# A change to a kernel

A Trainium2 kernel in raw Bass. Each change is traced through the code before it is run; then its result is given, and at the end why.

## The inputs

From the reference program:

~~~python
kernel_name = 'mk_gnn_preln_d2_gnn_r32_a006a5'
~~~

The reference program's inputs, by name, type and shape:

~~~text
x: float32 [3125, 64]
src: int32 [103125]
dst: int32 [103125]
edge_attr_32: float32 [103125, 32]
L0_gnn_W_att: float32 [4, 64, 64]
L0_gnn_a_src: float32 [4, 64]
L0_gnn_a_dst: float32 [4, 64]
L0_gnn_W_g: float32 [64, 64]
L0_gnn_b_g: float32 [64]
L0_gnn_W_w: float32 [128, 64]
L0_gnn_b_w: float32 [64]
L1_gnn_W1: float32 [5, 64, 128]
L1_gnn_b1: float32 [5, 128]
L1_gnn_W2: float32 [5, 128, 64]
L1_gnn_b2: float32 [5, 64]
L1_gnn_We1: float32 [5, 32, 64]
L1_gnn_be1: float32 [5, 64]
L1_gnn_We2: float32 [5, 64, 64]
L1_gnn_be2: float32 [5, 64]
L1_gnn_res_w: float32 [5]
L1_gnn_dot_scale: float32 [5]
L1_gnn_ln_g: float32 [5, 64]
L1_gnn_ln_b: float32 [5, 64]
~~~

## The kernel

This version passes the check below. Parts that the changes do not touch are left out, as marked.

~~~python
from contextlib import ExitStack
import numpy as np
import concourse.bass as bass
from concourse import mybir
from concourse.alu_op_type import AluOpType as ALU
ACT = mybir.ActivationFunctionType
AX = mybir.AxisListType
F32 = mybir.dt.float32
BF16 = mybir.dt.bfloat16
F16 = mybir.dt.float16
I32 = mybir.dt.int32
P = 128
N, F, E, ED = 3125, 64, 103125, 32
H, L = 4, 5
F2 = 2 * F
K = 8
SL = 4
T = -(-E // (P * K)) * K
EP = P * T
CH = T // K
LOOPS = CH // SL - 1
FULL = LOOPS * SL
LAST = E - (P - 1) * T
ON_ACT = 4
KPE = (2, 3)
KMAX = max(KPE)
WIDE = sum(KPE) * P
PE_COLS = CH * KMAX
PIECES = 4
NJ = 25
NJA = 20
HOT = 2 * NJA * WIDE // 2
PAIRS = (5 * CH + 1) // 2
LH = 1
K1 = 2
T0 = T // 2
NQ = N // NJ
GJ = 5
NG = NJ // GJ
W1R = F + H
W2R = 2 * F + 1
WH = F + 1
WG = F + H * WH
BIG = 1.0e38
MID = N // 2
NEG = 0.2
LEAK = 0.1
EPS = 1e-5
# ... lines 49 to 51 left out
CN = C_B1 + 1
CE = P
CW = CN + CE
CE1 = 2 * P
class Steps:
    def __init__(self, eng, sem, base=0):
        self.eng, self.sem, self.base, self.n = eng, sem, base, 0
    def done(self, ins):
        self.n += 1
        ins.then_inc(self.sem, 1)
        return self.n
    def wait(self, n):
        self.eng.wait_ge(self.sem, self.base + n)
    def then(self, ins):
        self.wait(self.done(ins))
def build(nc, x, src, dst, attr, W_att, a_src, a_dst, W_g, b_g, W_w, b_w, W1, b1, W2, b2, We1, be1, We2, be2,
          res_w, dot_scale, ln_g, ln_b, out):
    ctx = ExitStack()
    with ctx:
        def sb(name, shape, dt=F32):
            return ctx.enter_context(nc.sbuf_tensor(name, shape, dt))
        def sem(name):
            return ctx.enter_context(nc.semaphore(name))
        def dram(name, shape, dt=F32):
            return nc.dram_tensor(name, shape, dt, kind="Internal").ap()
# ... lines 77 to 90 left out
        mask = sb("mask", [P, T])
# ... lines 92 to 137 left out
        msg2 = stage[:, 0:2 * K * WG].rearrange("p (b k w) -> p b k w", b=2, k=K)
        run2 = stage[:, 2 * K * WG:].rearrange("p (b k w) -> p b k w", b=2, k=K)
# ... lines 140 to 142 left out
        after = 2 * K * WG
# ... lines 144 to 148 left out
        be1_c = sb("be1_c", [P, L])
# ... lines 150 to 165 left out
        used = [HOT - NJ * WG]
        def part(width):
            used[0] += width
            return stage[:, used[0] - width:used[0]]
# ... lines 170 to 237 left out
        psum = ctx.enter_context(nc.psum_tensor("psum", [P, 8, 512], F32))
# ... lines 239 to 262 left out
        hopcopy, msg_steps, gat_steps = sem("hopcopy"), sem("msg_steps"), sem("gat_steps")
# ... lines 264 to 274 left out
        at_ps, at_sb, ya_ps, ya_sb, e_ready, edge_steps = (sem(n) for n in (
            "at_ps", "at_sb", "ya_ps", "ya_sb", "e_ready", "edge_steps"))
# ... lines 277 to 294 left out
        def chunk_rows(rows, c, width):
            return rows[0:EP, :].rearrange("(p t) w -> p t w", p=P)[:, bass.ds(c * K, K), 0:width]
        def uses(s, n=SL):
            return len(range(s, CH, n))
        def node_rows(table):
            return table.rearrange("(q j) w -> q j w", j=NJ)
        def hot_at(pair, j):
            b = pair % 2
            return hot_a[:, b, j, :] if j < NJA else hot_b[b][:, j - NJA, :]
        def msgg(n):
            return psum[:, n % 2, :].rearrange("p (f k) -> p f k", k=K)
        def found(n):
            b = n % 2
            return psum[:, 4 + b:6 + b, :].rearrange("p b n -> p (b n)").rearrange("p (m n) -> p m n", n=2 * P)[:, 0:KPE[b], 0:3 * F]
        def found1(c):
            return psum[:, 3 + 3 * (c % 2), 0:K1 * 3 * W1R].rearrange("p (m n) -> p m n", n=3 * W1R)
        def halves(g):
            return (g + 1) * LH if g < CH else CH * LH + (g - CH + 1) * (L - LH)
        def ya(n):
            return psum[:, n % 3 if n < CH * LH else (n - CH * LH) % (L - LH), :]
        def nth(g, i):
            return halves(g - 1) + i
        def pass_of(g):
            return (0, g, attr_nat, attr_c, act_ring1[:, g % 2], e1_hop, 0, LH) if g < CH else \
                (1, g - CH, attr2_nat, attr2_c, act_ring2[:, (g - CH) % 2], e1_gat, LH, L - LH)
        def tail_at(g):
            return psum[0:NQ, (4, 5, 6, 1, 4)[g], 0:GJ * F]
        def sum_done(n):
            return 5 * n + 1
        def msg_done(n):
            return 5 * n + 2
        def carry_done(n):
            return 5 * n + 3
        def run_done(n):
            return 5 * n + 5
        def grp(g):
            return slice(g * GJ, (g + 1) * GJ)
        block = ctx.enter_context(nc.Block())
        @block.sync
        def _(sp):
            sp.dma_start(xin[:, :, :], x.rearrange("(q j) f -> q j f", j=NJ)).then_inc(x_in, 16)
            sp.dma_start(watt[:, :, :], W_att.rearrange("h i o -> i h o")).then_inc(att_in, 16)
            with nc.allow_non_contiguous_dma(reason="two vectors of 256 elements"):
                sp.dma_start(avec[:, 0, :], a_src.rearrange("h o -> o h")).then_inc(att_in, 16)
                sp.dma_start(avec[:, 1, :], a_dst.rearrange("h o -> o h")).then_inc(att_in, 16)
            sp.wait_ge(pads_set, 3)
            for to, of in ((src_i, src), (dst_i, dst)):
                sp.dma_start(to[0:P - 1, :], of[0:(P - 1) * T].rearrange("(p t) -> p t", p=P - 1))\
                    .then_inc(edges_in, 16)
                sp.dma_start(to[P - 1:P, 0:LAST], of[(P - 1) * T:E].rearrange("(p t) -> p t", p=1))\
                    .then_inc(edges_in, 16)
            with nc.allow_non_contiguous_dma(reason="first edge of each row"):
                sp.dma_start(next_i[0:P - 2, :], dst[T:(P - 1) * T].rearrange("(p t) -> p t", t=T)[:, 0:1]).then_inc(edges_in, 16)
                sp.dma_start(next_i[P - 2:P - 1, :], dst[(P - 1) * T:(P - 1) * T + 1].rearrange("(p t) -> p t", p=1))\
# ... lines 349 to 360 left out
            for a in range(2):
                sp.dma_start(half[:, a, :], zeros[:, :]).then_inc(ed_zeroed, 16)
            for rows, width in ((rows1, F), (rows2, WG), (rowsg, F)):
                sp.dma_start(rows[EP:EP + 1, :], zeros[0:1, 0:width]).then_inc(ed_zeroed, 16)
# ... lines 365 to 385 left out
            with nc.allow_non_contiguous_dma(reason="bias vectors"):
# ... lines 387 to 391 left out
                for q in range(2):
                    sp.dma_start(be1_c[q * F:(q + 1) * F, :], be1.rearrange("l d -> d l")).then_inc(e1_in, 16)
            def store_acts(g):
                a, c, _, _, ring, _, l0, layers = pass_of(g)
                for i in range(layers):
                    sp.wait_ge(ya_sb, nth(g, i) + 1)
                    sp.dma_start(acts[l0 + i, c, :, :], ring[:, i, :]).then_inc(act_out[a][c % 2], 16)
            def load_nat(g):
                _, c, nat, _, _, _, _, _ = pass_of(g)
                b = g % 2
                to = nat[:, b, :].rearrange("p (k d) -> p k d", d=ED)
                if g >= 2:
                    sp.wait_ge(at_ps, g - 1)
                most = attr[0:(P - 1) * T, :].rearrange("(p t) d -> p t d", p=P - 1)[:, c * K:(c + 1) * K, :]
                for lo, hi in ((0, P - 16), (P - 16, P - 1)):
                    sp.dma_start(to[lo:hi, :, :], most[lo:hi, :, :]).then_inc(nat_in[b], 16)
                last_rows = attr_last[c * K:(c + 1) * K, :].rearrange("(p k) d -> p k d", p=1)
                sp.dma_start(to[P - 1:P, :, :], last_rows).then_inc(nat_in[b], 16)
            def load_cols1(pair):
                if pair >= 2:
                    sp.wait_ge(hot1_done, pair - 1)
                for d in range(2):
                    at = (2 * pair + d) % CH * KMAX
                    of = pe_src[at + KMAX - K1:at + KMAX, :].rearrange("m e -> (m e)")
                    sp.dma_start(src_row1[:, pair % 2, d * K1 * P:(d + 1) * K1 * P], of.partition_broadcast(NQ))\
                        .then_inc(src1_in[pair % 2], 16)
            sp.wait_ge(pe_src_out, 48)
# ... lines 419 to 425 left out
            for c in range(CH):
                if c % 2 == 0 and c + 4 <= CH:
                    load_cols1((c + 4) // 2)
                if c + 2 < CH:
# ... lines 430 to 432 left out
                sp.dma_start(chunk_rows(rows1, c, F), run1[:, c % SL, :, :]).then_inc(rows1_out[c % SL], 16)
            load_nat(CH)
            load_nat(CH + 1)
            for g in range(NG):
                sp.wait_ge(t2_ready, g + 1)
                if g == 0:
                    sp.wait_ge(t2h_ready, 1)
                sp.dma_start(node_rows(table2)[:, grp(g), :], t2[:, grp(g), :]).then_inc(t2_out, 16)
            sp.wait_ge(ed_scattered, NJ * 16)
            sp.wait_ge(cross_sb, NJ)
            sp.dma_start(sm_a, ed_edges[0:EP, :].rearrange("(p t) h -> p t h", p=P)).then_inc(edx_in, 16)
            load_nat(CH + 2)
            store_acts(CH)
            for c in range(CH):
                if c + 3 < CH:
                    load_nat(CH + c + 3)
                if c + 1 < CH:
                    store_acts(CH + c + 1)
                sp.wait_ge(gat_steps, (c + 3) * K)
                sp.dma_start(chunk_rows(rows2, c, WG), run2[:, c % 2, :, :]).then_inc(rows2_out[c % 2], 16)
            sp.wait_ge(zero_set, 1)
            loads = [(pack[0:F, :, C_W1:C_W1 + F2], W1.rearrange("l d m -> d l m")),
                     (pack[F:P, :, C_W1:C_W1 + F2], W1.rearrange("l d m -> d l m")),
                     (pack[:, :, C_W2:C_W2 + F], W2.rearrange("l m d -> m l d")),
                     (pack[:, :, C_B1], b1.rearrange("l m -> m l"))]
            for q in range(2):
                loads.append((pack[q * F:(q + 1) * F, :, CN + q * F:CN + (q + 1) * F], We2.rearrange("l d e -> d l e")))
            assert len(loads) == N_PACK
            with nc.allow_non_contiguous_dma(reason="bias vectors"):
                for to, of in loads:
                    sp.dma_start(to, of).then_inc(pack_in, 16)
            def load_edges(l, c):
                n = l * CH + c
                s = n % SL
                if n >= SL:
                    sp.wait_ge(e_ready, n - SL + 1)
                sp.dma_start(act_in[:, s, :], acts[l, c, :, :]).then_inc(act_ready[s], 16)
                if n % 2 == 0:
                    if n >= SL:
                        sp.wait_ge(hot_done, n // 2 - 1)
                    for d in range(2):
                        at = (n + d) % CH * KMAX
                        of = pe_src[at + KMAX - KPE[d]:at + KMAX, :].rearrange("m e -> (m e)")
                        sp.dma_start(src_row[:, n // 2 % 2, d * KPE[0] * P:(d * KPE[0] + KPE[d]) * P],
                                     of.partition_broadcast(NQ)).then_inc(src_in[n // 2 % 2], 16)
            def store_g(l, c):
                n = l * CH + c
                sp.wait_ge(rows_ready, n + 1)
                sp.dma_start(chunk_rows(rowsg, c, F), run1[:, n % SL, :, :]).then_inc(rowsg_out[n % SL], 16)
            def store_table(l):
                for g in range(NG):
                    sp.wait_ge(h_sb, l * NG + (g + 1))
                    sp.dma_start(node_rows(tableh)[:, grp(g), :], hsb[:, grp(g), :]).then_inc(table_out, 16)
            for a, layers in ((0, LH), (1, L - LH)):
                for b in range(2):
                    sp.wait_ge(act_out[a][b], 16 * layers * uses(b, 2))
            sp.wait_ge(pe_src_out, 48)
            sp.wait_ge(x_ready, NG)
# ... lines 491 to 506 left out
        def _(pool):
            def settle():
                pool.sem_inc(passed[0], 1)
# ... lines 510 to 530 left out
            pool.iota(node_id[:, :], [[1, NJ]], base=-MID, channel_multiplier=NJ,
                      allow_small_or_imprecise_dtypes=True).then_inc(node_id_set, 1)
            pool.iota(q_row[:, :], [[NJ, NQ]], base=0, channel_multiplier=0,
                      allow_small_or_imprecise_dtypes=True).then_inc(consts_set, 1)
            pool.iota(j_row[:, :], [[1, NJ]], base=0, channel_multiplier=0,
                      allow_small_or_imprecise_dtypes=True).then_inc(consts_set, 1)
            pool.iota(dst16[:, T:T + 1], [[0, 1]], base=0, channel_multiplier=1,
                      allow_small_or_imprecise_dtypes=True).then_inc(consts_set, 1)
            pool.iota(bound[:, :], [[T, P]], base=T, channel_multiplier=0,
                      allow_small_or_imprecise_dtypes=True).then_inc(consts_set, 1)
            pool.iota(spare[:, :], [[1, NJ]], base=EP, channel_multiplier=NJ,
                      allow_small_or_imprecise_dtypes=True).then_inc(consts_set, 1)
            pool.memset(ones[:, :], 1.0).then_inc(consts_set, 1)
            pool.memset(t2[:, :, 2 * F:], 1.0).then_inc(consts_set, 1)
            pool.memset(run1[:, SL - 1, K - 1, :], 0.0).then_inc(consts_set, 1)
            pool.memset(run2[:, 1, K - 1, :], 0.0).then_inc(consts_set, 1)
            pool.memset(be_rows[:, :, :], 0.0).then_inc(consts_set, 1)
            pool.memset(ones16[:, :], 1.0).then_inc(consts_set, 1)
            pool.memset(last_i[:, :], EP).then_inc(consts_set, 1)
            pool.iota(slot_i[:, :], [[1, NJ]], base=EP, channel_multiplier=NJ).then_inc(consts_set, 1)
            def gather_chunk(c, s, table, ring, ready, cols):
                for k in range(cols):
                    pool.indirect_dma_start(ring[:, s, k, :], None, table,
                                            bass.IndirectOffsetOnAxis(ap=src_i[:, c * K + k:c * K + k + 1], axis=0))\
                        .then_inc(ready[s], 16)
            def gather_nodes(rows, to, arrived):
                for j in range(NJ):
                    pool.indirect_dma_start(to[:, j, :], None, rows,
                                            bass.IndirectOffsetOnAxis(ap=last_i[:, j:j + 1], axis=0))\
                        .then_inc(arrived[j // GJ], 16)
# ... lines 561 to 581 left out
            pool.indirect_dma_start(ed0[:, :], None, ed_nodes,
                                    bass.IndirectOffsetOnAxis(ap=dst_i[:, 0:1], axis=0)).then_inc(ed0_in, 16)
            pool.wait_ge(t2_out, NG * 16)
            settle()
# ... lines 586 to 593 left out
            for b in range(2):
                pool.wait_ge(act_out[1][b], 16 * (L - LH) * uses(b, 2))
            settle()
            gather_nodes(rows2, agg2_all, agg_in)
# ... lines 598 to 612 left out
        def es_group(act, copy, g):
            act.wait_ge(h0_T, g + 1)
            copy(hT[:, :, :], psum[0:F, 2:4, :].rearrange("p b n -> p (b n)")[:, 0:GJ * P]
                 .rearrange("p (k n) -> p k n", n=P)[:, :, 0:NQ]).then_inc(h0_Tsb, 1)
            act.wait_ge(es_ps, g + 1)
            scores = psum[0:NQ, 1, 64:64 + GJ * 2 * H].rearrange("q (k h) -> q k h", k=GJ)
            copy(t1[:, grp(g), F:F + H], scores[:, :, 0:H]).then_inc(es_sb, 1)
            copy(ed_sb[:, grp(g), :], scores[:, :, H:2 * H]).then_inc(es_sb, 1)
        @block.scalar
        def _(act):
            copy = nc.scalar.copy
            def settle():
                act.sem_inc(passed[2], 1)
            def ln_sqrt(g):
                return nc.scalar.activation(st_std[:, g % 2, :], st_var[:, g % 2, :], ACT.Sqrt, scale=1.0 / F, bias=eps_f[:, 0:1])
            act.wait_ge(early_set, 2)
            for g in range(NG):
# ... lines 630 to 636 left out
                if g == NG - 1:
                    act.wait_ge(src_T_ps, 1)
                    copy(src_T[:, 0:2, :], psum[:, 6, 0:2 * P].rearrange("p (i e) -> p i e", i=2))
                    copy(src_T[0:PE_COLS - 2 * P, 2, :], psum[0:PE_COLS - 2 * P, 6, 2 * P:3 * P]).then_inc(src_T_sb, 1)
                es_group(act, copy, g)
            copy(t2[:, :, F:2 * F], t1[:, :, 0:F]).then_inc(t2h_ready, 1)
            act.wait_ge(weights_in, N_WEIGHTS * 16)
            act.wait_ge(consts_set, N_CONSTS)
            def copy_attr(g):
                _, _, _, to, _, _, _, _ = pass_of(g)
                act.wait_ge(at_ps, g + 1)
                if g >= 2:
                    act.wait_ge(ya_ps, halves(g - 2))
                    settle()
                copy(to[:, g % 2, :], psum[:, 4 + g % 2, 0:2 * P]).then_inc(at_sb, 1)
            def leaked(g):
                a, c, _, _, ring, _, l0, layers = pass_of(g)
                for i in range(layers):
                    act.wait_ge(ya_ps, nth(g, i) + 1)
                    if c >= 2:
                        act.wait_ge(act_out[a][c % 2], 16 * layers * (c // 2))
                        settle()
                    nc.scalar.activation(ring[:, i, :], ya(nth(g, i)), ACT.Identity,
                                         bias=be_leak[:, l0 + i:l0 + i + 1], scale=LEAK).then_inc(ya_z, 1)
            act.wait_ge(e1_in, 160)
            nc.scalar.mul(be_leak[:, :], be1_c[:, :], LEAK).then_inc(be_leak_set, 1)
            act.wait_ge(be_leak_set, 1)
            copy_attr(0)
            for c in range(CH):
                if c + 1 < CH:
                    copy_attr(c + 1)
                leaked(c)
                act.wait_ge(g1_ready[c % SL], 16 * (K - K1) * (c // SL + 1))
                act.wait_ge(sum1_done, c + 1)
                settle()
                copy(es_w[:, c * K:(c + 1) * K, :], gather1[:, c % SL, :, F:F + H]).then_inc(es_done, 1)
            for j in range(NJ):
                act.wait_ge(cross_T, j + 1)
                copy(cross[:, j, :], psum[:, 2 + j % 2, 0:NQ]).then_inc(cross_sb, 1)
            copy_attr(CH)
            act.wait_ge(wgT_ps, 1)
            copy(wgT[:, :], psum[0:F, 6, 0:F]).then_inc(wgT_sb, 1)
            act.wait_ge(fold_ps, 1)
            nc.scalar.mul(fold[:, 0:2, :], psum[:, 7, 0:2 * F].rearrange("p (c f) -> p c f", c=2), 1.0 / H).then_inc(fold_sb, 1)
            copy(fold[0:F, 2, :], psum[0:F, 7, 2 * F:3 * F]).then_inc(fold_sb, 1)
            copy(fold_b[:, :], psum[0:1, 7, 3 * F:4 * F]).then_inc(fold_sb, 1)
            act.wait_ge(w_arg, 1)
            nc.scalar.activation(es_w[:, :, :], es_w[:, :, :], ACT.Exp).then_inc(w_ready, 1)
            def messages(c, s, n):
                act.wait_ge(g2_ready[s], n * (16 * K))
                act.wait_ge(gat_steps, (c + 1) * K)
                settle()
                for k in range(ON_ACT):
                    for h in range(H):
                        weight = es_w[:, bass.ds(c * K + k, 1), h]
                        nc.scalar.activation(msg2[:, s % 2, k, F + h * WH:F + (h + 1) * WH], gather2[:, s, k, F:W2R],
                                             ACT.Copy, scale=weight)
                copy(msg2[:, s % 2, :, 0:F], gather2[:, s, :, 0:F]).then_inc(hopcopy, 1)
                if c + 2 < CH:
                    copy_attr(CH + c + 2)
                if c + 1 < CH:
                    leaked(CH + c + 1)
            copy_attr(CH + 1)
            leaked(CH)
            act.wait_ge(w_ready, 1)
            for i in range(LOOPS):
                for s in range(SL):
                    messages(i * SL + s, s, i + 1)
            for c in range(FULL, CH):
                messages(c, c % SL, c // SL + 1)
            for j in range(NJ):
                act.wait_ge(aT_ps, j + 1)
                copy(aT[:, j % 2, 0:2, :], psum[:, 5 + j % 2, 0:2 * P].rearrange("p (c q) -> p c q", c=2)[:, :, 0:NQ])
                copy(aT[0:F, j % 2, 2, :], psum[0:F, 5 + j % 2, 2 * P:2 * P + NQ]).then_inc(aT_sb, 1)
                if j >= GJ and j % GJ == 3:
                    act.wait_ge(ln_var, NG + j // GJ)
                    ln_sqrt(j // GJ - 1).then_inc(ln_std, 1)
            def node_weights(l):
                copy(cur_n[:, :], pack[:, bass.ds(l, 1), 0:CN].rearrange("p a c -> p (a c)")).then_inc(cur_n_ready, 1)
            def edge_weights(l):
                copy(cur[:, :], pack[:, bass.ds(l, 1), CN:].rearrange("p a c -> p (a c)")).then_inc(cur_ready, 1)
                copy(cur_be[:, :], be_parts[:, bass.ds(l, 1), :].rearrange("p a f -> p (a f)")).then_inc(cur_ready, 1)
            def copy_xT(l, g):
                act.wait_ge(xT_ps, l * NG + (g + 1))
                copy(xT[:, 0:2, :], psum[:, 0, 0:2 * P].rearrange("p (m n) -> p m n", n=P)[:, :, 0:NQ])
                copy(xT[0:F, 2, :], psum[0:F, 0, 2 * P:2 * P + NQ]).then_inc(xT_sb, 1)
            def biased(l, g):
                act.wait_ge(y_ps, l * NG + (g + 1))
                b = g % 2 if l == 0 else 0
                for u in range(2):
                    of = psum[:, 2 + 3 * b + u, 0:(3 - u) * P].rearrange("p (m n) -> p m n", n=P)[:, :, 0:NQ]
                    ins = nc.scalar.activation(z2[b][:, u::2, :], of, ACT.Identity, bias=cur_n[:, C_B1:C_B1 + 1])
                ins.then_inc(z_sb, 1)
            def edge_acts(l):
                def spread_mask(c):
                    n = l * CH + c
                    if n >= 2:
                        act.wait_ge(edge_steps, run_done(n - 2))
                    of = mask[:, c * K + 1:(c + 1) * K].unsqueeze(1).to_broadcast([P, F, K - 1])
                    copy(mask_x[:, n % 2, :, 1:K], of).then_inc(mask_set, 1)
                def by_rows(c):
                    n = l * CH + c
                    s = n % SL
                    act.wait_ge(edge_steps, run_done(n))
                    if n >= SL:
                        act.wait_ge(rowsg_out[s], 16 * (n // SL))
                        settle()
                    copy(run1[:, s, :, :], run_t[:, n % 2, :, :].rearrange("p f k -> p k f")).then_inc(rows_ready, 1)
# ... lines 745 to 786 left out
        def _(pe):
            mm = nc.tensor.matmul
            def settle():
                pe.sem_inc(passed[1], 1)
# ... lines 791 to 801 left out
            def transpose_group(x_tile, bank, signal):
                for k in range(GJ):
                    ins = nc.tensor.transpose(psum[0:F, bank + k // 4, (k % 4) * P:(k % 4) * P + NQ],
                                              x_tile[:, k, :], ident[0:NQ, 0:NQ])
                ins.then_inc(signal, 1)
# ... lines 807 to 809 left out
            for g in range(NG):
# ... lines 811 to 819 left out
                for k in range(GJ):
                    ins = mm(psum[0:NQ, 1, 64 + k * 2 * H:64 + (k + 1) * 2 * H], hT[:, k, :], vvec[:, :],
                             start=True, stop=True)
                ins.then_inc(es_ps, 1)
                if g + 1 < NG:
# ... lines 825 to 827 left out
            for a in range(2):
                ins = mm(psum[:, 0, a * P:(a + 1) * P], ones[:, :], diag[:, a, :], start=True, stop=True)
            ins.then_inc(bc_ready, 1)
            def rows_of(i):
                j, a = i // 2, i % 2
                pe.wait_ge(row_hot_set, j + 1)
                if i:
                    pe.wait_ge(counted, i)
                mm(psum[0:NQ, 7, 0:T0 + a], row_hot[:, j % 2, :], dst16[:, a * T0:(a + 1) * T0 + a], start=True, stop=True)\
                    .then_inc(count_ps, 1)
            def transpose_attr(g):
                _, _, nat, _, _, _, _, _ = pass_of(g)
                b = g % 2
                pe.wait_ge(nat_in[b], 48 * (g // 2 + 1))
                if g >= 2:
                    pe.wait_ge(at_sb, g - 1)
                settle()
                for u in range(2):
                    ins = nc.tensor.transpose(psum[:, 4 + b, u * P:(u + 1) * P], nat[:, b, u * P:(u + 1) * P], ident[:, :])
                ins.then_inc(at_ps, 1)
            def first_halves(g):
                _, _, _, of, _, e1, _, layers = pass_of(g)
                pe.wait_ge(at_sb, g + 1)
                settle()
                for i in range(layers):
                    n = nth(g, i)
                    ahead = 3 if n < CH * LH else L - LH
                    if n >= ahead:
                        pe.wait_ge(ya_sb, n - ahead + 1)
                        settle()
                    for u in range(2):
                        ins = mm(ya(n)[:, u * 2 * P:(u + 1) * 2 * P], e1[:, i, u * P:(u + 1) * P], of[:, g % 2, :],
                                 start=True, stop=True)
                    ins.then_inc(ya_ps, 1)
            def look_up1(c):
                pe.wait_ge(hot1_done, c // 2 + 1)
                if c >= 2:
                    pe.wait_ge(sum1_done, c - 1)
                settle()
                for m in range(K1):
                    at = (c % 2 * K1 + m) * P
                    for j in range(NJ):
                        ins = mm(found1(c)[:, m, :], hot1[c // 2 % 2 * NJ + j][:, at:at + P],
                                 parts1[:, j, :, :].rearrange("q a w -> q (a w)"), start=(j == 0), stop=(j == NJ - 1))
                ins.then_inc(found1_ps, 1)
            pe.wait_ge(bc_used, 2)
            pe.wait_ge(e1_in, 160)
            pe.wait_ge(src_T_sb, 1)
            pe.wait_ge(parts1_ready, NG)
            transpose_attr(0)
            look_up1(0)
            for c in range(CH):
                if c + 1 < CH:
# ... lines 881 to 886 left out
                elif c == 2 * NJ + 1:
                    pe.wait_ge(incl_ready, 1)
                    mm(psum[0:NQ, 7, 0:1], shift[0:NQ, 0:NQ], incl[:, NJ - 1:NJ], start=True, stop=True).then_inc(before_ps, 1)
            pe.wait_ge(at_sb, CH)
            pe.wait_ge(ya_sb, CH * LH)
            pe.wait_ge(crossq_ready, 1)
            for j in range(NJ):
# ... lines 894 to 896 left out
            def tails_group(g, tail, ready, used, base):
                if g == NG - 1:
                    pe.wait_ge(used, base + 1)
                    settle()
                for k in range(GJ):
                    ins = mm(tail_at(g)[:, k * F:(k + 1) * F], cross[:, g * GJ + k, :], tail, start=True, stop=True)
                ins.then_inc(ready, 1)
            def tails(tail, ready, used, base):
                for g in range(NG):
                    tails_group(g, tail, ready, used, base)
            for a in range(2):
                pe.wait_ge(diag4_ready, a + 1)
                mm(psum[:, a, :], ones[:, :], diag4[:, :, :].rearrange("p h n -> p (h n)"),
                   start=True, stop=True).then_inc(bc4_ready, 1)
            pe.wait_ge(cross_sb, NJ)
            pe.wait_ge(hop_steps, CH * K)
# ... lines 913 to 915 left out
            pe.wait_ge(c1_used, NG)
            transpose_attr(CH)
            pe.wait_ge(weights_in, N_WEIGHTS * 16)
            nc.tensor.transpose(psum[0:F, 6, 0:F], wg_sb[:, :], ident[0:F, 0:F]).then_inc(wgT_ps, 1)
            for c in range(2):
                mm(psum[:, 7, c * F:(c + 1) * F], wattT[:, 2 * c:2 * c + 2, :].rearrange("o h i -> o (h i)"), ww_sb[:, 0, :],
                   start=True, stop=True)
            mm(psum[0:1, 7, 3 * F:4 * F], ones[0:1, 0:1], bw_row[0:1, :], start=True, stop=False)
            mm(psum[0:1, 7, 3 * F:4 * F], bg_col[:, :], ww_sb[:, 1, :], start=False, stop=True)
            pe.wait_ge(wgT_sb, 1)
            mm(psum[0:F, 7, 2 * F:3 * F], wgT[:, :], ww_sb[:, 1, :], start=True, stop=True).then_inc(fold_ps, 1)
            pe.wait_ge(w_arg, 1)
            for c in range(CH):
                if c + 1 < CH:
                    transpose_attr(CH + c + 1)
                first_halves(CH + c)
            pe.wait_ge(ya_sb, halves(2 * CH - 1))
            pe.wait_ge(at_sb, 2 * CH)
            pe.wait_ge(gat_steps, (CH + 2) * K)
            settle()
            pe.wait_ge(fold_sb, 3)
            mm(psum[0:NQ, 7, 0:F], ones[0:1, 0:NQ], fold_b[0:1, :], start=True, stop=True).then_inc(fold_ps, 1)
            tail2 = run2[:, (CH - 1) % 2, K - 1, :]
            def tails2(g):
                if g:
                    pe.wait_ge(c2_used, g)
                for k in range(GJ):
                    ins = mm(psum[0:NQ, k, 0:WG], cross[:, g * GJ + k, :], tail2, start=True, stop=True)
                ins.then_inc(c2_ready, 1)
            tails2(0)
            for i in range(NJ + 1):
                if i < NJ:
                    if i % GJ == 0:
                        if i // GJ + 1 < NG:
                            tails2(i // GJ + 1)
                        pe.wait_ge(cat2_ready, i // GJ + 1)
                    if i >= 2:
                        pe.wait_ge(aT_sb, i - 1)
                    for c in range(3):
                        w = P if c < 2 else F
                        ins = nc.tensor.transpose(psum[0:w, 5 + i % 2, c * P:c * P + NQ],
                                                  cat2[:, i // GJ % 2, i % GJ, c * P:c * P + w], ident[0:NQ, 0:NQ])
                    ins.then_inc(aT_ps, 1)
                if i:
                    j = i - 1
                    g, k = j // GJ, j % GJ
                    if k == 0:
                        pe.wait_ge(fold_sb, 4)
                    if k == 0 and g:
                        pe.wait_ge(x1_used, g)
                    o = psum[0:NQ, 7, k * F:(k + 1) * F]
                    pe.wait_ge(aT_sb, j + 1)
                    for c in range(3):
                        w = P if c < 2 else F
                        ins = mm(o, aT[0:w, j % 2, c, :], fold[0:w, c, :], start=(c == 0), stop=(c == 2))
                    if k == GJ - 1:
                        ins.then_inc(x1_ps, 1)
            def transpose_x(l, g):
                pe.wait_ge(x_ready, l * NG + (g + 1))
                settle()
                for m in range(3):
                    of = xg[:, g * GJ + 2 * m:min(g * GJ + 2 * m + 2, (g + 1) * GJ), :].rearrange("q k f -> q (k f)")
                    w = of.shape[-1]
                    ins = nc.tensor.transpose(psum[0:w, 0, m * P:m * P + NQ], of, ident[0:NQ, 0:NQ])
                ins.then_inc(xT_ps, 1)
            def first_product(l, g, banks):
                pe.wait_ge(xT_sb, l * NG + (g + 1))
                settle()
                for k in range(GJ):
                    half = slice(k % 2 * F, k % 2 * F + F)
                    ins = mm(psum[:, banks + k % 2, k // 2 * P:k // 2 * P + NQ], cur_n[half, C_W1:C_W1 + F2], xT[half, k // 2, :],
                             start=True, stop=True)
                ins.then_inc(y_ps, 1)
            def second_product(l, g, of):
                pe.wait_ge(y_sb, l * NG + (g + 1))
                if g:
                    pe.wait_ge(h_sb, l * NG + g)
                settle()
                for k in range(GJ):
                    ins = mm(psum[0:NQ, 7, k * F:(k + 1) * F], of[:, k, :], cur_n[:, C_W2:C_W2 + F], start=True, stop=True)
                ins.then_inc(h_ps, 1)
            def node_mlp_first():
                pe.wait_ge(cur_n_ready, 1)
                settle()
                pe.wait_ge(x1_used, NG)
                transpose_x(0, 0)
                for g in range(NG + 1):
                    if g < NG:
                        first_product(0, g, 2 + g % 2 * 3)
                    if g + 1 < NG:
                        transpose_x(0, g + 1)
                    if g:
                        second_product(0, g - 1, yp2[(g - 1) % 2])
            def node_mlp(l, tail):
                pe.wait_ge(cur_n_ready, l + 1)
                settle()
                for g in range(NG):
                    transpose_x(l, g)
                    first_product(l, g, 2)
                    if g == 0:
                        tails_group(NG - 1, tail, cg_ready, cg_used, (l - 1) * NG)
                    second_product(l, g, yp)
# ... lines 1018 to 1054 left out
            def tail_g(l):
                return run1[:, (l * CH + CH - 1) % SL, K - 1, :]
# ... lines 1057 to 1065 left out
        def _(dve):
# ... lines 1067 to 1070 left out
            def per_node(v, g, width=F):
                return v[:, grp(g)].unsqueeze(2).to_broadcast([NQ, GJ, width])
            def centred(xs, g):
                return stt(cen[:, g % 2, :, :], xs, float(F), st_sum[:, g % 2, :].unsqueeze(2).to_broadcast([NQ, GJ, F]),
                           ALU.mult, ALU.subtract)
            def square_sum(st, n, g):
                st.wait(n)
                st.then(tt(sq[:, :, :], cen[:, g % 2, :, :], cen[:, g % 2, :, :], ALU.mult))
                nc.vector.tensor_reduce(st_var[:, g % 2, :], sq[:, :, :], AX.X, ALU.add).then_inc(ln_var, 1)
            def norm_relu(st, xs, g, to, n_std, signal):
                front, back = g < NG, g > 0
# ... lines 1082 to 1106 left out
            st.done(nc.vector.memset(pen[:, T:T + 1], -BIG))
            st.then(tt(mask[:, 1:T], dst_f[:, 1:T], dst_f[:, 0:T - 1], ALU.is_equal))
            st.done(ts(pen[:, 0:T], mask[:, :], 1.0, BIG, ALU.subtract, ALU.mult))
            st.done(ts(pen_first[:, :], dst_f[:, :], dst_f[:, 0:1], 1.0, ALU.is_equal, ALU.subtract))
            st.then(ts(pen_last[:, :], dst_f[:, :], dst_f[:, T - 1:T], 1.0, ALU.is_equal, ALU.subtract))
# ... lines 1112 to 1123 left out
            ts(pen_m[:, 0, :], psum[:, 0, 0:P], dst_f[:, 0:1], None, ALU.is_equal).then_inc(bc_used, 1)
            ts(pen_m[:, 1, :], psum[:, 0, P:2 * P], dst_f[:, T - 1:T], None, ALU.is_equal).then_inc(bc_used, 1)
            dve.wait_ge(bc_used, 2)
            st.done(tt(pen_m[:, 0, :], pen_m[:, 0, :], below[:, :], ALU.mult))
            st.then(tt(pen_m[:, 1, :], pen_m[:, 1, :], above[:, :], ALU.mult))
            st.then(ts(pen_m[:, :, :], pen_m[:, :, :], 1.0, BIG, ALU.subtract, ALU.mult))
            def running_sums(to, c, rows, steps, n, between):
                prev = run1[:, (to - 1) % SL, K - 1, :]
                for k in range(K):
                    stt(run1[:, to, k, :], prev, mask[:, bass.ds(c * K + k, 1)], rows[:, k, :], ALU.mult, ALU.add)\
                        .then_inc(steps, 1)
                    prev = run1[:, to, k, :]
                    between(k)
                    dve.wait_ge(steps, n + (k + 1))
            def leaky_edges(g, i):
                _, _, _, _, ring, _, l0, _ = pass_of(g)
                n = nth(g, i)
                dve.wait_ge(ya_z, n + 1)
                stt(ring[:, i, :], ya(n), be1_c[:, l0 + i:l0 + i + 1], ring[:, i, :],
                    ALU.add, ALU.max).then_inc(ya_sb, 1)
            def one_hot1(pair, j0, j1):
                b = pair % 2
                if j0 == 0:
                    dve.wait_ge(src1_in[b], 32 * (pair // 2 + 1))
                for j in range(j0, j1):
                    ins = ts(hot1[b * NJ + j], src_row1[:, b, :], node_id[:, j:j + 1], None, ALU.is_equal)
                if j1 == NJ:
                    ins.then_inc(hot1_done, 1)
            def rows_from(j):
                ts(from_head[:, :], q_row[:, :], head_j[:, 0, j:j + 1], None, ALU.is_ge).then_inc(from_head_set, 1)
            def rows_between(j):
                dve.wait_ge(from_head_set, j + 1)
                stt(row_hot[:, j % 2, :], q_row[:, :], head_j[:, 1, j:j + 1], from_head[:, :], ALU.is_lt, ALU.mult)\
                    .then_inc(row_hot_set, 1)
            def count_rows(i):
                j, a = i // 2, i % 2
                dve.wait_ge(count_ps, i + 1)
                ins = stt(up_to[:, :], psum[0:NQ, 7, 0:T0], node_id[:, j:j + 1], ones[0:NQ, 0:1].to_broadcast([NQ, T0]),
                          ALU.is_le, ALU.mult, accum_out=count[:, a, j:j + 1])
                if a:
                    ins = nc.vector.tensor_copy(row_of[:, j:j + 1], psum[0:NQ, 7, T0:T0 + 1])
                ins.then_inc(counted, 1)
            def ends_of_nodes():
                dve.wait_ge(counted, 2 * NJ)
                st.then(stt(incl, row_of[:, :], float(T), count[:, 0, :], ALU.mult, ALU.add))
                tt(incl, incl, count[:, 1, :], ALU.add).then_inc(incl_ready, 1)
            def node_numbers():
                dve.wait_ge(incl_ready, 1)
# ... lines 1172 to 1177 left out
                st.then(tt(lastc, lastc, nonempty, ALU.mult))
                ts(last_i[0:NQ, :], lastc, float(EP), None, ALU.add).then_inc(last_ready, 1)
                st.then(tt(first, last, deg, ALU.subtract))
                st.done(ts(first, first, 1.0, None, ALU.add))
# ... lines 1182 to 1249 left out
            for b in range(2):
                dve.wait_ge(act_out[0][b], 16 * LH * uses(b, 2))
            for h in range(H):
                st.done(nc.vector.tensor_tensor_scan(highest[:, :, h], pen[:, 0:T], es_w[:, :, h], 0.0, ALU.add, ALU.max))
# ... lines 1254 to 1262 left out
            for a in range(2):
                dve.wait_ge(bc4_ready, a + 1)
                tt(reached, psum[:, a, :].rearrange("p (h n) -> p h n", h=H),
                   pen_m[:, a, :].unsqueeze(1).to_broadcast([P, H, P]), ALU.add).then_inc(bc4_used, 1)
                dve.wait_ge(bc4_used, a + 1)
                st.then(nc.vector.tensor_reduce(carry[:, a, :], reached, AX.X, ALU.max))
# ... lines 1269 to 1272 left out
            for g in range(NG):
                dve.wait_ge(agg_in[g], GJ * 16)
                dve.wait_ge(c1_ready, g + 1)
                tt(agg[:, grp(g), :], agg[:, grp(g), :], tail_at(g).rearrange("q (k f) -> q k f", f=F),
                   ALU.add).then_inc(c1_used, 1)
                dve.wait_ge(c1_used, g + 1)
                tt(t2[:, grp(g), 0:F], agg[:, grp(g), :], per_node(cmean, g), ALU.mult).then_inc(t2_ready, 1)
# ... lines 1280 to 1282 left out
            for h in range(H):
                st.done(nc.vector.tensor_tensor_scan(sm_b[:, :, h], mask[:, :], sm_a[:, :, h], 0.0, ALU.mult, ALU.add))
            st.wait(st.n)
            scores = (es_w[:, :, :], highest)
            n = [st.done(tt(v, v, sm_b, ALU.add)) for v in scores]
            for v, m in zip(scores, n):
                st.wait(m)
                v = v.rearrange("p t h -> p (t h)")
                m = st.done(stt(v, v, NEG, v, ALU.mult, ALU.max))
            st.wait(m)
            tt(es_w[:, :, :], es_w[:, :, :], highest, ALU.subtract).then_inc(w_arg, 1)
            dve.wait_ge(w_ready, 1)
            def weigh(c, s, k):
                return tt(msg2[:, s % 2, k, F:WG].rearrange("p (h w) -> p h w", h=H),
                          gather2[:, s, k, F:W2R].unsqueeze(1).to_broadcast([P, H, WH]),
                          es_w[:, bass.ds(c * K + k, 1), :].rearrange("p a h -> p (a h)").unsqueeze(2)
                          .to_broadcast([P, H, WH]), ALU.mult)
            ON_DVE = K - ON_ACT
            def gat_chunk(c, s, n1):
                s1 = (s + 1) % SL
                dve.wait_ge(hopcopy, c + 1)
                if c >= 2:
                    dve.wait_ge(rows2_out[c % 2], 16 * (c // 2))
                dve.wait_ge(msg_steps, (c + 1) * ON_DVE)
                prev = run2[:, (s - 1) % 2, K - 1, :]
                for k in range(K):
                    stt(run2[:, s % 2, k, :], prev, mask[:, bass.ds(c * K + k, 1)], msg2[:, s % 2, k, :],
                        ALU.mult, ALU.add).then_inc(gat_steps, 1)
                    prev = run2[:, s % 2, k, :]
                    if c + 1 < CH and 3 <= k < 3 + L - LH:
                        leaky_edges(CH + c + 1, k - 3)
                    if n1 is not None and k >= ON_ACT:
                        if k == ON_ACT:
                            dve.wait_ge(g2_ready[s1], n1 * (16 * K))
                        weigh(c + 1, s1, k).then_inc(msg_steps, 1)
                    dve.wait_ge(gat_steps, (c + 2) * K + (k + 1))
            for i in range(L - LH):
                leaky_edges(CH, i)
            dve.sem_inc(gat_steps, 2 * K)
            dve.wait_ge(g2_ready[0], 16 * K)
            for k in range(ON_ACT, K):
                weigh(0, 0, k).then_inc(msg_steps, 1)
            for i in range(LOOPS):
                for s in range(SL):
                    gat_chunk(i * SL + s, s, i + (1 + (s + 1) // SL))
            for c in range(FULL, CH):
                gat_chunk(c, c % SL, (c + 1) // SL + 1 if c + 1 < CH else None)
            def gat_nodes(g):
                dve.wait_ge(agg_in[g], 2 * GJ * 16)
                dve.wait_ge(c2_ready, g + 1)
                tt(agg2[:, grp(g), :], agg2[:, grp(g), :], psum[0:NQ, 0:GJ, 0:WG], ALU.add).then_inc(c2_used, 1)
                dve.wait_ge(c2_used, g + 1)
                heads = agg2[:, grp(g), F:WG].rearrange("q j (h w) -> q j h w", h=H)
                st.then(ts(recd[:, :, :], heads[:, :, :, F], 1e-16, None, ALU.max))
                st.then(nc.vector.reciprocal(recd[:, :, :], recd[:, :, :]))
                c2 = cat2[:, g % 2, :, :]
                if g >= 2:
# ... lines 1340 to 1344 left out
            def residual(g):
                dve.wait_ge(x1_ps, g + 1)
                tt(x1[:, grp(g), :], xin[:, grp(g), :], psum[0:NQ, 7, 0:GJ * F].rearrange("q (k f) -> q k f", f=F),
                   ALU.add).then_inc(x1_used, 1)
                dve.wait_ge(x1_used, g + 1)
            dve.wait_ge(fold_ps, 2)
            tt(xin[:, :, :], xin[:, :, :], psum[0:NQ, 7, 0:F].unsqueeze(1).to_broadcast([NQ, NJ, F]), ALU.add).then_inc(fold_sb, 1)
            dve.wait_ge(fold_sb, 4)
            for g in range(NG + 1):
# ... lines 1354 to 1359 left out
            def one_hot(pair, j0, j1):
                b = pair % 2
                if j0 == 0:
                    dve.wait_ge(src_in[b], 32 * (pair // 2 + 1))
                for j in range(j0, j1):
                    ins = ts(hot_at(pair, j), src_row[:, b, :], node_id[:, j:j + 1], None, ALU.is_equal)
                if j1 == NJ:
                    ins.then_inc(hot_done, 1)
            def split_h(st, l):
                dve.wait_ge(h_sb, l * NG + NG)
                st.then(nc.vector.tensor_copy(parts[:, :, 0, :], hsb[:, :, :]))
                st.then(tt(agg[:, :, :], hsb[:, :, :], parts[:, :, 0, :], ALU.subtract))
                st.then(nc.vector.tensor_copy(parts[:, :, 1, :], agg[:, :, :]))
                tt(parts[:, :, 2, :], agg[:, :, :], parts[:, :, 1, :], ALU.subtract).then_inc(parts_ready, 1)
            def leaky(l, g):
                dve.wait_ge(z_sb, l * NG + (g + 1))
                b = g % 2 if l == 0 else 0
                stt(yp2[b], z2[b], LEAK, z2[b], ALU.mult, ALU.max).then_inc(y_sb, 1)
            def add_b2(l, g):
                dve.wait_ge(h_ps, l * NG + (g + 1))
                tt(hsb[:, grp(g), :], psum[0:NQ, 7, 0:GJ * F].rearrange("q (k f) -> q k f", f=F),
                   b2_rows[:, bass.ds(l, 1), :].to_broadcast([NQ, GJ, F]), ALU.add).then_inc(h_sb, 1)
            def edge_sums(l, gs):
                gs.then(nc.vector.tensor_copy(cur_ln[:, :], lnp[:, bass.ds(l, 1), :].rearrange("q a c -> q (a c)")))
                gs.then(tt(cur_ln[:, 2 * F:2 * F + 1], cur_ln[:, 2 * F:2 * F + 1], cur_ln[:, 2 * F + 1:2 * F + 2], ALU.mult))
                dve.sem_inc(passed[3], 1)
                def edge_chunk(c):
                    n = l * CH + c
                    s, b = n % SL, n % 2
                    def piece(i, late=False):
                        at = (1 - b) * PIECES + i
                        if (n + 3) // 2 < PAIRS and late == (c == CH - 1):
                            one_hot((n + 3) // 2, NJ * at // (2 * PIECES), NJ * (at + 1) // (2 * PIECES))
                    dve.wait_ge(found_ps, n + 1)
                    nc.vector.tensor_reduce(gatherg[:, s, K - KPE[b]:, :], found(n).rearrange("p m (a f) -> p m f a", a=3),
                                            AX.X, ALU.add).then_inc(edge_steps, 1)
                    piece(0)
                    dve.wait_ge(edge_steps, sum_done(n))
# ... lines 1398 to 1427 left out
            def node_norm(l, gs, more):
                for g in range(NG + 1):
# ... lines 1430 to 1457 left out
                    if back:
                        gs.wait(m)
                        tt(xg[:, grp(g - 1), :], cen[:, b, :, :], cur_ln[:, F:2 * F].unsqueeze(1).to_broadcast([NQ, GJ, F]),
                           ALU.add).then_inc(x_ready, 1)
                    if front:
                        square_sum(gs, n, g)
# ... lines 1464 to 1492 left out
            dve.wait_ge(x_ready, (L + 1) * NG)
            tt(xin[:, :, :], x1[:, :, :], xg[:, :, :], ALU.add).then_inc(out_ready, 1)
    return nc
N_WEIGHTS = 3 + 1 + 4 + 4
N_PACK = 4 + 2
N_CONSTS = 22
N_BE = 6
N_GINE_STEPS = 2 + NG * (4 + 3) + 3
def kernel(x, src, dst, edge_attr_32, **weights):
# ... lines 1502 to 1509 left out
    for i, a in enumerate(ordered):
        a = np.ascontiguousarray(a)
        arrays[f"in_{i}_dram"] = a
        args.append(nc.dram_tensor(f"in_{i}_dram", a.shape, mybir.dt.from_np(a.dtype), kind="ExternalInput").ap())
    out = nc.dram_tensor("out_dram", (N, F), F32, kind="ExternalOutput").ap()
# ... lines 1515 to 1517 left out
~~~

## The check

Each version is built for the chip and then run in the instruction-level simulator with its race detector on. The run must end, and the outputs must be finite and agree with the reference within bounds. A version can fail by a data race, a semaphore race, a deadlock, NaN or inf, wrong values, a read of memory that it has not written, or a refusal by the build. The simulator fills memory that was never written with NaN and refuses most reads of bytes that still belong to an earlier tile. The race detector takes semaphore waits and drains, with what follows from them, as order. Queue order serves between TensorE's matmuls and transposes, except in the row-tile case below; on another engine it does not order a compute instruction's write after an earlier compute instruction's read, whatever the distance. It also counts as data races, when nothing orders them, two engines on one PSUM bank and 32-partition quadrant, reads included; two matmuls from different row tiles of one tiling mode into one bank and quadrant; and two Pool instructions in which different Q7 cores both read or both write the same 16 partitions, the cores being counted from each operand's start partition. A wait on an engine's compute instruction covers its earlier compute instructions. Most reads of SBUF or PSUM bytes last written under another tensor's name are refused, padding included.

## Change 1, to the kernel above

~~~diff
--- before.py
+++ after.py
@@ -448,7 +448,7 @@
                     load_nat(CH + c + 3)
                 if c + 1 < CH:
                     store_acts(CH + c + 1)
-                sp.wait_ge(gat_steps, (c + 3) * K)
+                sp.wait_ge(gat_steps, 2 * (c + 3) * K)
                 sp.dma_start(chunk_rows(rows2, c, WG), run2[:, c % 2, :, :]).then_inc(rows2_out[c % 2], 16)
             sp.wait_ge(zero_set, 1)
             loads = [(pack[0:F, :, C_W1:C_W1 + F2], W1.rearrange("l d m -> d l m")),
@@ -684,7 +684,7 @@
             nc.scalar.activation(es_w[:, :, :], es_w[:, :, :], ACT.Exp).then_inc(w_ready, 1)
             def messages(c, s, n):
                 act.wait_ge(g2_ready[s], n * (16 * K))
-                act.wait_ge(gat_steps, (c + 1) * K)
+                act.wait_ge(gat_steps, 2 * (c + 1) * K)
                 settle()
                 for k in range(ON_ACT):
                     for h in range(H):
@@ -849,16 +849,20 @@
                 _, _, _, of, _, e1, _, layers = pass_of(g)
                 pe.wait_ge(at_sb, g + 1)
                 settle()
-                for i in range(layers):
+                step = min(layers, 2)
+                for i in range(0, layers, step):
                     n = nth(g, i)
                     ahead = 3 if n < CH * LH else L - LH
-                    if n >= ahead:
-                        pe.wait_ge(ya_sb, n - ahead + 1)
+                    if n + step - 1 >= ahead:
+                        pe.wait_ge(ya_sb, n + step - ahead)
                         settle()
-                    for u in range(2):
-                        ins = mm(ya(n)[:, u * 2 * P:(u + 1) * 2 * P], e1[:, i, u * P:(u + 1) * P], of[:, g % 2, :],
-                                 start=True, stop=True)
-                    ins.then_inc(ya_ps, 1)
+                    for v in range(2):
+                        for d in range(step):
+                            u = (v + d) % 2
+                            half = slice(u * F, (u + 1) * F)
+                            ins = mm(ya(n + d)[:, u * 2 * P:(u + 1) * 2 * P], e1[half, i + d, u * P:(u + 1) * P],
+                                     of[half, g % 2, :], start=True, stop=True)
+                    ins.then_inc(ya_ps, step)
             def look_up1(c):
                 pe.wait_ge(hot1_done, c // 2 + 1)
                 if c >= 2:
@@ -931,7 +935,7 @@
                 first_halves(CH + c)
             pe.wait_ge(ya_sb, halves(2 * CH - 1))
             pe.wait_ge(at_sb, 2 * CH)
-            pe.wait_ge(gat_steps, (CH + 2) * K)
+            pe.wait_ge(gat_steps, 2 * (CH + 2) * K)
             settle()
             pe.wait_ge(fold_sb, 3)
             mm(psum[0:NQ, 7, 0:F], ones[0:1, 0:NQ], fold_b[0:1, :], start=True, stop=True).then_inc(fold_ps, 1)
@@ -1306,8 +1310,11 @@
                 dve.wait_ge(msg_steps, (c + 1) * ON_DVE)
                 prev = run2[:, (s - 1) % 2, K - 1, :]
                 for k in range(K):
-                    stt(run2[:, s % 2, k, :], prev, mask[:, bass.ds(c * K + k, 1)], msg2[:, s % 2, k, :],
-                        ALU.mult, ALU.add).then_inc(gat_steps, 1)
+                    for d in range(2):
+                        part = slice(d * WG // 2, (d + 1) * WG // 2)
+                        dve.wait_ge(gat_steps, 2 * ((c + 2) * K + k) - 1 + d)
+                        stt(run2[:, s % 2, k, part], prev[:, part], mask[:, bass.ds(c * K + k, 1)], msg2[:, s % 2, k, part],
+                            ALU.mult, ALU.add).then_inc(gat_steps, 1)
                     prev = run2[:, s % 2, k, :]
                     if c + 1 < CH and 3 <= k < 3 + L - LH:
                         leaky_edges(CH + c + 1, k - 3)
@@ -1315,10 +1322,9 @@
                         if k == ON_ACT:
                             dve.wait_ge(g2_ready[s1], n1 * (16 * K))
                         weigh(c + 1, s1, k).then_inc(msg_steps, 1)
-                    dve.wait_ge(gat_steps, (c + 2) * K + (k + 1))
             for i in range(L - LH):
                 leaky_edges(CH, i)
-            dve.sem_inc(gat_steps, 2 * K)
+            dve.sem_inc(gat_steps, 4 * K)
             dve.wait_ge(g2_ready[0], 16 * K)
             for k in range(ON_ACT, K):
                 weigh(0, 0, k).then_inc(msg_steps, 1)
~~~

### Trace

1. The diff, hunk by hunk.
- Sync, `rows2` store: the wait on `gat_steps` goes from `(c + 3) * K` to `2 * (c + 3) * K`.
- Scalar, `messages`: the wait goes to `2 * (c + 1) * K`.
- TensorE, `first_halves`: layers are taken `step` at a time. Each matmul takes 64 partitions of `e1` and `attr_c` (`half`) in place of 128. The order of matmuls over banks changes, and `ya_ps` rises by `step`.
- TensorE, before the tails: the wait goes to `2 * (CH + 2) * K`.
- VectorE, `gat_chunk`: each running sum splits into two column parts, each with its own wait and increment. The wait at the end of each `k` goes.
- VectorE: the initial `sem_inc` goes from `2 * K` to `4 * K`.

2. Constants. `T = ceil(103125 / 1024) * 8 = 808`, so `CH = 101`. `K = 8`, `LH = 1`, `L - LH = 4`, `LOOPS = 24`, `FULL = 96`. `WG = 64 + 4 * 65 = 324`.

3. Do the rescaled `gat_steps` numbers agree? The start value is 32, and each chunk adds 16, so after chunk c the value is 48 + 16c.
- The store of chunk c waits for 2(c + 3)8 = 16c + 48, exactly the end of chunk c.
- `messages(c)` waits for 16c + 16, the end of chunk c-2, the last reader of `msg2[:, c % 2]`. For c = 0 and c = 1 that is 16 and 32, met by the initial increment.
- TensorE waits for 2 * 103 * 8 = 1648 = 48 + 16 * 100, the end of chunk 100.
All three agree. Some of the Pool and VectorE code is left out, so another waiter on `gat_steps` there cannot be excluded.

4. Are the split sums ordered? `dve.wait_ge(gat_steps, 2 * ((c + 2) * K + k) - 1 + d)`.
- At c = 0, k = 0 the waits are 31 and 32, met by the initial 32.
- Part 0 of k = 0 makes 33, and part 1 makes 34. At k = 1, part 0 waits for 33 and reads `prev[:, 0:162]`, written by the instruction that made 33. Part 1 waits for 34 and reads columns 162 to 323, written by the one that made 34.
- At c = 50, k = 0, part 0 waits for 831. Chunk 49 ends at 832, and its k = 7 part 0 makes 831.
- At c = 100, k = 7, the waits are 1646 and 1647, and the last part brings 1648.
Each read follows its writer by a semaphore, with one instruction of slack. The increments all come from one in-order engine, so no other increment can meet these waits. The columns split as 0:162 and 162:324, with no gap or overlap.

5. What did the removed end-of-k wait protect besides? `weigh(c + 1, s1, k)` writes `msg2[:, (c + 1) % 2, k]`, last read by chunk c-1. It runs only for k >= 4 of chunk c, after the waits of that chunk, which lie beyond every part of chunk c-1. Writing `run2[:, s % 2, k]` follows chunk c-2's reads by the same waits, and `rows2_out` covers the store. After chunk 100, `gat_nodes` waits on `c2_ready`, which TensorE raises only after 1648. The removal closes.

6. Do the half operands keep the values? `of` holds transposed attributes, so partition = (k % 4) * 32 + d. Output half `u` has 128 partitions, which is two edges of 64 features, so `u` needs edges 2u and 2u+1: partitions 64u to 64u + 63. `half = slice(u * F, (u + 1) * F)` is exactly that. The other rows of `e1` must then be zero for the old product to be right; its fill is in left-out lines. Both operands start on the same partition, 0 or 64, which is a legal tile start. Nothing here points at wrong values.

7. Are the `ya_sb` waits still enough to reuse banks? In the second pass `step = 2`, `ahead = 4`: the wait is `ya_sb >= n - 2`. Item n + 1 reuses the bank of item n - 3, which is free at count n - 2. In the first pass `step = 1` the wait is `n - 2`, as before. `ya_ps` rises by 2 after both items, so `leaked`'s waits for n + 1 are met late, but met. The last matmul of the group carries the increment. The Trainium skill's overview gives compute semaphores as incremented by 1; whether an increment of 2 on a matmul is refused is not settled by the printed lines.

8. Can the two matmuls into one bank run at once? Formerly every matmul spanned 128 partitions of the array. Now each contracts over 64, so u = 0 sits in row tile 0 and u = 1 in row tile 64, of the same tiling mode.
First pass: `layers = LH = 1`, `step = 1`. The loop gives for v = 0, d = 0: u = 0, `ya(0)[:, 0:256]`; for v = 1, d = 0: u = 1, `ya(0)[:, 256:512]`. `ya(0)` is `psum[:, 0, :]`, one 2 KiB bank of 512 fp32 values, and both outputs cover partitions 0 to 127. So these are adjacent matmuls from different row tiles, into the same bank and all four quadrants, at disjoint columns. No wait stands between them: both `wait_ge` calls come before the `v` loop, and `ins.then_inc` after it.

9. Does queue order save it? The Trainium skill's PSUM page says different row tiles cannot access one PSUM bank at the same time, that software must synchronise them, and that such writes raised the collision error when measured. Its TensorE page says matmuls in different row groups start about 4 ns apart and run concurrently. Completing in program order does not separate the writes. The check also takes queue order between TensorE's matmuls and transposes, except for different row tiles of one tiling mode into one bank and quadrant. Disjoint columns are no defence, because a collision is counted by bank and quadrant.
By contrast `first_product` uses halves by `k % 2` but sends them to `banks + k % 2`, so its two row tiles have separate banks.

10. The second pass, with `step = 2`. The order is (u0, bank of n), (u1, bank of n + 1), (u1, bank of n), (u0, bank of n + 1). The alternation separates neighbours, yet the first and third still come from different row tiles into one bank. The second shares the third's row tile, but nothing orders the first against the second. So this pair is also unordered, though less exposed than the first pass's.

11. Weighing. The VectorE split and the rescaled counts hold on the printed lines. The increment of 2 is a small open doubt about the build. The fault that stands is in `first_halves`: from the first call, `first_halves(0)`, two row tiles write PSUM bank 0 with no order, whatever the schedule. The forecast is a data race reported on PSUM during the first edge pass.

Verdict before the run: it fails with a data race (chance of passing: 4 in 100).

### Result

The version failed with a data race.

~~~text
PsumBankConflict: PSUM bank conflict (core 0): PE WRITE(psum) and the earlier PE WRITE(psum) both use PSUM bank 0, partitions 0-31, and nothing orders them: the earlier instruction is PE instruction #122 and engine PE is only synchronized with PE instructions through #69. PSUM collision: two Tensor Engine matmuls from different row tiles (stationary operands at SBUF partitions 0 and 64, tiling mode 64x128) write the same PSUM bank quadrant (partitions 0-127 and 0-127) without ordering. The PE array runs different row tiles of one tiling mode concurrently; on trn2 this is NRT error 1004 (PSUM_COLLISION) at 4 or more fp32 columns per matmul and silently wrong sums at 1-2 columns.
Prior Instruction I-29028 :  PE Matmult out=[dt.float32@psum_set:[[4096, 128], [1, 256]]] in=[dt.float32@cross_set+512:[[3125, 64], [1, 256]], dt.float32@arena_set+16516:[[18468, 64], [1, 128]]] start_tensor_calc=True stop_tensor_calc=True tile_size=(64, 128) tile_position=(0, 0) 
Current Instruction I-29029 :  PE Matmult out=[dt.float32@psum_set+256:[[4096, 128], [1, 256]]] in=[dt.float32@cross_set+200512:[[3125, 64], [1, 256]], dt.float32@arena_set+1198596:[[18468, 64], [1, 128]]] start_tensor_calc=True stop_tensor_calc=True tile_size=(64, 128) tile_position=(64, 0)  update:S[ya_ps]++1
~~~

## Trying a fix

Step 8 found this fault: PE #122 at tile_position (0, 0) and its successor at (64, 0) write bank 0, order known only through #69. Step 10's pairs share it. A repair must supply a completion wait between the `v` rounds, on a semaphore that already exists, such as `es_ps`.

~~~diff
--- before.py
+++ after.py
@@ -846,4 +846,5 @@
                     ins = nc.tensor.transpose(psum[:, 4 + b, u * P:(u + 1) * P], nat[:, b, u * P:(u + 1) * P], ident[:, :])
                 ins.then_inc(at_ps, 1)
+            tile_steps = Steps(pe, es_ps, NG)
             def first_halves(g):
                 _, _, _, of, _, e1, _, layers = pass_of(g)
@@ -863,4 +864,6 @@
                             ins = mm(ya(n + d)[:, u * 2 * P:(u + 1) * 2 * P], e1[half, i + d, u * P:(u + 1) * P],
                                      of[half, g % 2, :], start=True, stop=True)
+                        if v == 0:
+                            tile_steps.then(ins)
                     ins.then_inc(ya_ps, step)
             def look_up1(c):
~~~

Round `v == 0` ends with an increment of `es_ps` and a wait for it, so round 1 follows both matmuls of a pair. The printed score groups leave `es_ps` at NG = 5, and their waits on ScalarE come earlier; later increments are ordered after the counted ones. The new risk is another increment of `es_ps` in left-out lines, which would make the base wrong. The zero rows of `e1` and the VectorE split remain untested. Chance of passing: 84 in 100.

The patched version passed the check.

The pass confirms that a completion wait between the rounds orders the two row tiles, and that counting on from `es_ps` at NG fits the left-out lines. It cures the fault; the patched version was not run on a chip. Given up is the overlap of the rounds: in the first pass the two halves run one after the other, while the second keeps a pair in separate banks side by side. The `VectorE` split passed only together with the rest. The try's "must supply a completion wait" is too strict: sending the two row tiles to separate banks would also remove the fault.

## Why change 1 failed

The Trainium skill's PSUM page decides the case: different row tiles may not access one bank at the same time, and software must order them. Before the change each of these matmuls contracted over all 128 partitions, so there was one row tile and queue order was enough. A chip would be harmed too: that page measured the collision error at 4 or more fp32 columns per matmul, and each matmul here writes 256.

The trace in hindsight. The forecast was right; steps 8 and 9 decided it. Step 4 is false in one place: "At c = 100, k = 7, the waits are 1646 and 1647". The expression gives 2 * (816 + 7) - 1 = 1645, then 1646; the two parts then make 1647 and 1648, so the ordering still holds. Step 10 names one exposed pair, the first and third matmuls; the second and fourth, both into the bank of n + 1, are a second one. Step 7's doubt about an increment of 2 is settled for the build: the patched version keeps `ins.then_inc(ya_ps, step)`. Step 6 rested on the left-out fill of `e1`; the patched version halves the contraction in both passes, and its agreement with the reference supports that step.

To carry over. When a matmul's contraction is cut so that matmuls fall into different row tiles, for example from 128 to 64 SBUF partitions, check which PSUM bank and quadrants each row tile writes. Writes from two row tiles of one tiling mode into the same bank and quadrant need a completion wait or an explicit drain between them, even at disjoint columns; separate banks remove the need.
